# A change to a kernel

A Trainium2 kernel in raw Bass. Each change is traced through the code before it is run; then its result is given, and at the end why.

## The inputs

The reference program's inputs, by name, type and shape:

~~~text
x: float32 [16, 256, 256]
ctx_1024: float32 [16, 256, 256]
mask_BxS2_if1: int32 [16, 256]
L0_attn_w_qkv: float32 [768, 256]
L0_attn_w_proj: float32 [256, 256]
L0_attn_q_norm_w: float32 [16]
L0_attn_k_norm_w: float32 [16]
L0_xattn_Wq: float32 [256, 256]
L0_xattn_Wk: float32 [256, 256]
L0_xattn_Wv: float32 [256, 256]
L0_xattn_Wo: float32 [256, 256]
L0_ffn_routing_token: float32 [256]
L0_ffn_gamma_l: float32 [256]
L0_ffn_w1_l: float32 [128, 256]
L0_ffn_b1_l: float32 [128]
L0_ffn_w2_l: float32 [256, 128]
L0_ffn_b2_l: float32 [256]
L0_ffn_gamma_h: float32 [256]
L0_ffn_w1_h: float32 [1024, 256]
L0_ffn_b1_h: float32 [1024]
L0_ffn_w2_h: float32 [256, 1024]
L0_ffn_b2_h: float32 [256]
~~~

## The kernel

This version passes the check below. Parts that the changes do not touch are left out, as marked.

~~~python
from contextlib import ExitStack
import numpy as np
import concourse.bass as bass
from concourse import mybir
B, T, D, H = 16, 256, 256, 16
HD = D // H
P = 128
TT = T // P
C = D // P
HC = P // HD
TERMS_Q = (0, 0, 0, 1, 1, 2)
TERMS_K = (0, 1, 2, 0, 1, 0)
# ... lines 13 to 18 left out
HG = 4
NG = H // HG
NB = T // VW
PG = NG // C
# ... lines 23 to 26 left out
def build(nc, io):
# ... lines 28 to 31 left out
    with ctx:
        def sb(name, shape, dt=f32):
            return ctx.enter_context(nc.sbuf_tensor(name, shape, dt))
        def sem(name):
            return ctx.enter_context(nc.semaphore(name))
# ... lines 37 to 52 left out
        maski = sb("maski", [B, T], i32); maskf = sb("maskf", [B, T]); maskb = sb("maskb", [B, T], bf16)
        xT = sb("xT", [P, C, T]); xTp = [sb(f"xT{part}", [P, C, T], f32r) for part in ("high", "low")]
        ctxT = sb("ctxT", [P, C, T]); ctxp = [sb(f"ctx{part}", [P, C, T], f32r) for part in ("high", "low")]
        x1T = sb("x1T", [P, C, T])
        xnh = sb("xnh", [P, C, T], f32r); xnl = sb("xnl", [P, C, T], f32r)
# ... lines 58 to 61 left out
        rstd = [None] + [sb(f"rstd{a}", [P, TT]) for a in (1, 2, 3)]
        ve = [None] + [sb(f"ve{a}", [P, TT]) for a in (1, 2, 3)]
        nmean3 = sb("nmean3", [P, TT])
        xo = [None, sb("x1", [P, TT, D]), sb("x2", [P, TT, D]), sb("x3", [P, TT, D])]
        sq = sb("sq", [P, TT, 2 * D]); ss = sb("ss", [P, TT, 2 * H]); rr = sb("rr", [P, TT, 2 * H]); ms = sb("ms", [P, TT, 2 * H]); nt = sb("nt", [P, TT, 2 * H])
        qn = sb("qn", [P, TT, 2 * D]); rot = sq; qc = sb("qc", [P, TT, 2 * D]); qr = sb("qr", [P, TT, 2 * D])
        xn = sb("xn", [P, TT, D])
        part2 = sb("part2", [P, TT]); ss2 = sb("ss2", [P, TT])
        x2b = sb("x2b", [P, TT, D]); rr2 = sb("rr2", [P, TT]); ssm = sb("ssm", [P, TT])
        warm = sb("warm", [P, 1])
        minus_half = sb("minus_half", [P, TT])
        nat = [None] + [[sb(f"nat{a}{s}", [P, 3, C * T], bf16) for s in "qk"] for a in (1, 2)]
        rest = sb("rest", [P, C * T])
        stk = [None] + [[sb(f"stk{a}{s}", [K_ALL, H, T], bf16) for s in "qk"] for a in (1, 2)]
        va1 = [sb(f"va1{n}", [P, TT, H, VW]) for n in "ab"]; va2 = sb("va2", [P, TT, H, VW])
        mx3 = sb("mx3", [P, H, 3])
        mx2 = sb("mx2", [P, TT, H])
        nm = [None] + [sb(f"nm{a}", [P, TT, H]) for a in (1, 2)]
        nr = [None] + [sb(f"nr{a}", [P, TT, H]) for a in (1, 2)]
# ... lines 81 to 87 stand in the diff
        g = sb("g", [P, FCH, T])
        b2 = y[3]
        staged = pr[:, :, :].rearrange("p h t -> p (h t)")
        wqk1raw = staged[:, 0:2 * C * D].rearrange("p (c n) -> p c n", c=C)
        wv1raw = staged[:, 2 * C * D:3 * C * D].rearrange("p (c n) -> p c n", c=C)
        wk2raw, wv2raw = [staged[:, n * C * D:(n + 1) * C * D].rearrange("p (c n) -> p c n", c=C) for n in (3, 4)]
        w1raw = g[:, :, :].rearrange("p j t -> p (j t)").rearrange("p (c n) -> p c n", c=C)
        kb = nc.dram_tensor("kb", [B, T], bf16)
        bank = [ctx.enter_context(nc.psum_tensor(f"bank{i}", [P, 512], f32)) for i in range(8)]
        bankb = [bk[:, :].bitcast(bf16) for bk in bank]
        OT_BANK, FFN_BANK = 3, 4
        QK1_BANK, V_BANK = (4, 7), (None, 5, 7)
        X1T_BANK, XNT_BANK = 6, 7
        MAX_BANK = (None, 3, 7)
        PROJ_BANK = (None, 6, 7)
        SPLIT_BANK = (None, (5, 6), (6, 5))
        HIDDEN_BANK = (4, 3)
        def two(name):
            return [None, sem(name + "1"), sem(name + "2")]
        s_xhigh = sem("xT_high_ready"); s_xlow = sem("xT_low_ready"); s_whalf = sem("self_weights_halved"); s_chalf = sem("cross_weights_halved"); s_chigh = sem("ctx_high_ready"); s_clow = sem("ctx_low_ready")
        s_wqk1 = sem("wqk1_loaded"); s_wself = sem("self_weights_loaded"); s_wcross = sem("cross_weights_loaded"); s_wffn = sem("ffn_weights_loaded")
        s_const = sem("consts_ready"); s_mask = sem("keybias_step"); s_rows = sem("fixed_rows_ready")
        s_table = sem("rope_table_step"); s_scaled = sem("ffn_weights_scaled"); s_halved = sem("w1_high_ready"); s_w1 = sem("w1_halves_ready"); s_xnhigh = sem("xn_high_ready")
        s_kb = sem("keybias_stored"); s_pool = sem("pool_step")
        s_xT = sem("xT_loaded"); s_ctxT = sem("ctxT_loaded"); s_x0 = sem("x0_loaded")
        s_qk1 = sem("qk1_ready"); s_sq = sem("squares_ready"); s_ss = sem("dve_ss");
        s_qn = sem("qn_ready"); s_rot = sem("pool_rot"); s_rope = sem("rope_ready")
        s_v = two("v_ready"); s_va = two("va_ready")
        s_nat = two("nat_ready"); s_hi = two("hi_ready"); s_rest = two("dve_rest"); s_mid = two("dve_mid")
        s_split = two("split_ready"); s_stk = two("stack_loaded")
# ... lines 118 to 124 stand in the diff
        s_bn = [None] + [sem(f"dve_bn{a}") for a in (1, 2, 3)]
        s_mv = [None] + [sem(f"dve_mv{a}") for a in (1, 2, 3)]
        s_rs = [None] + [sem(f"dve_rs{a}") for a in (1, 2, 3)]
        s_ve = [None] + [sem(f"var{a}_ready") for a in (1, 2, 3)]
        s_x = [None] + [sem(f"x{a}_ready") for a in (1, 2, 3)]
        s_nm3 = sem("negated_mean3_ready"); s_x1t = sem("x1T_ready"); s_x1T = sem("x1T_copied")
        s_p2 = sem("dve_part2"); s_ss2 = sem("dve_ss2"); s_sc2 = sem("scale2_ready"); s_ssm = sem("ssm_ready"); s_xn = sem("xn_ready")
        s_xnt = sem("xnT_ready"); s_xnT = sem("xnT_low_ready"); s_x2b = sem("x2b_ready"); s_x1c = sem("x1c_ready"); s_new = sem("dve_newton")
        s_h = sem("hidden_ready"); s_g = sem("gelu_ready"); s_out = sem("out_stored"); s_warm = sem("exp_table_loaded")
        def wait(eng, s, value):
            if isinstance(value, int) and value <= 0:
                return
            eng.wait_ge(s, value)
        def wait_apart(eng, *waits):
            for s, value in waits:
                wait(eng, s, value)
        def tokens(dram, b):
            return dram[bass.ds(b, 1)].rearrange("o (t p) d -> p (o t) d", p=P)
        def dims(dram, b):
# ... lines 144 to 148 left out
        def live(b):
            return not isinstance(b, int) or 0 <= b < B
# ... lines 151 to 153 left out
        turns = [turn for i in range(B + 1) for turn in (("S", 1, i), ("S", 2, i - 1), ("T", 1, i), ("T", 2, i - 1))
                 if 0 <= turn[2] < B]
        RING = (0, 1, 2)
        def ring_bank(kind, a, b, h):
            return bank[RING[(H * turns.index((kind, a, b)) + h) % len(RING)]]
# ... lines 159 to 162 left out
                eng.wait_ge((s_mx if before == "S" else s_exp)[a0], H * b0 + tile % H + 1)
# ... lines 164 to 172 left out
        def rotate(eng, ops, b):
            for t in range(TT):
# ... lines 175 to 180 left out
                for s in range(2):
# ... lines 182 to 184 left out
                    for half in range(2):
                        last = ops.tensor_tensor(rv[:, s, :, half, :], qv[:, s, :, 1 - half, :],
                                               ropeS[:, t, s:s + 1, half * h2:(half + 1) * h2]
                                               .to_broadcast([P, H, h2]), ALU.mult)
                last.then_inc(s_rot, 1)
                eng.wait_ge(s_rot, n + 1)
                for s in range(2):
                    pairs = "p (j c d) -> p j c d"
                    last = ops.tensor_tensor(qr[:, t, s * D:(s + 1) * D].rearrange("p (c d j) -> p j c d", c=C, d=HD),
                                           qc[:, t, s * D:(s + 1) * D].rearrange(pairs, c=C, d=HD),
                                           rot[:, t, s * D:(s + 1) * D].rearrange(pairs, c=C, d=HD), ALU.add)
                last.then_inc(s_rope, 1)
        block = ctx.enter_context(nc.Block())
        @block.sync
        def _(sp):
# ... lines 200 to 217 left out
            def stacks(a, b):
                if a == 2 and (first(b) or b == B - 1):
                    sp.wait_ge(s_st[1], H * (b + 1))
                elif a == 2 or b > 1:
                    sp.wait_ge(s_st[a], H * b)
                if a == 2:
                    if first(b):
                        sp.wait_ge(s_rows, 3)
                    load(stack_of(2, b)[1][ROW_BIAS:ROW_BIAS + 1, :, :],
                         kb.ap()[bass.ds(b, 1), :].rearrange("o (h t) -> o h t", h=1).to_broadcast([1, H, T]), s_stk[2])
# ... lines 228 to 230 left out
            def maxima(a, b):
                sp.wait_ge(s_mT[a], b + 1)
                load(stack_of(a, b)[0][ROW_MAX:ROW_MAX + 3, :, :], mT[a][:, :], s_ml[a])
            def step(i):
# ... lines 235 to 240 left out
                if live(s):
                    maxima(1, s)
                if live(c):
                    maxima(2, c)
# ... lines 245 to 258 left out
        def _(pe):
            def mm(out, lhsT, rhs, start, stop, check=False):
                return nc.tensor.matmul(out, lhsT, rhs, start=start, stop=stop, skip_group_check=check)
            def tok_proj(out, src, t, w, lo, n):
                for c in range(C):
                    last = mm(out, src[:, c, t * P:(t + 1) * P], w[:, c, lo:lo + n], c == 0, c == C - 1)
                return last
            def halves_proj(out, src, t, w, low_weights=0):
                products = [(x, y, c) for x, y in ((src[0], w[0]), (src[1], w[0]), (src[0], w[1])) for c in range(C)]
                for n, (x, y, c) in enumerate(products):
                    if n == 2 * C and low_weights:
                        pe.wait_ge(s_whalf, low_weights)
                    last = mm(out, x[:, c, t * P:(t + 1) * P], y[:, c, :], n == 0, n == len(products) - 1)
                return last
            def dim_proj(out, w, lo, src):
                for c in range(C):
                    last = mm(out, w[:, c, lo:lo + P], src[:, c, :], c == 0, c == C - 1)
                return last
            def four_transposes(k, src):
                for c in range(C):
                    for t in range(TT):
                        last = nc.tensor.transpose(bank[k][:, c * T + t * P:c * T + (t + 1) * P],
                                                   src[:, t, c * P:(c + 1) * P], idf[:, :])
                return last
            def qk1(b, t):
# ... lines 284 to 289 left out
                elif t == 1 and live(b - 3):
                    pe.wait_ge(s_mT[2], b - 2)
                halves_proj(bank[QK1_BANK[t]][:, :], xTp, t, wqk1, 2 if first(b) else 0).then_inc(s_qk1, 1)
            def v1(b):
# ... lines 294 to 297 left out
                elif live(b - 1):
                    pe.wait_ge(s_rest[1], 2 * (b - 1) + 1)
                for t in range(TT):
                    last = halves_proj(bank[V_BANK[1]][:, t * D:(t + 1) * D], xTp, t, wv1)
                last.then_inc(s_v[1], 1)
# ... lines 303 to 305 left out
            def k2(b):
# ... lines 307 to 311 left out
                elif live(b - 1):
                    pe.wait_ge(s_rest[2], 2 * (b - 1) + 1)
                for m in range(C):
                    out = bank[SPLIT_BANK[2][1]][:, m * T:(m + 1) * T]
                    products = [(w, x, c) for w, x in ((wk2[0], ctxp[0]), (wk2[0], ctxp[1]), (wk2[1], ctxp[0])) for c in range(C)]
                    for n, (w, x, c) in enumerate(products):
                        last = mm(out, w[:, c, m * P:(m + 1) * P], x[:, c, :], n == 0, n == len(products) - 1)
                last.then_inc(s_nat[2], 1)
            def v2(b):
                if live(b - 1):
                    pe.wait_ge(s_y[2], b)
                elif live(b + 2):
                    pe.wait_ge(s_qn, TT * (b + 3))
                for t in range(TT):
                    last = halves_proj(bank[V_BANK[2]][:, t * D:(t + 1) * D], ctxp, t, wv2)
                last.then_inc(s_v[2], 1)
            def q2(b):
                pe.wait_ge(s_x1T, b + 1)
                for c in range(C):
                    last = dim_proj(bank[SPLIT_BANK[2][0]][:, c * T:(c + 1) * T], wq2, c * P, x1T)
                last.then_inc(s_nat[2], 1)
            def transpose_xn(b):
                pe.wait_ge(s_xn, TT * (b + 1))
                if live(b + 1):
                    pe.wait_ge(s_mT[2], b + 2)
                four_transposes(XNT_BANK, xn).then_inc(s_xnt, 1)
            def hidden(b, j):
                if j == 0:
                    if first(b):
                        pe.wait_ge(s_w1, 1)
                    pe.wait_ge(s_xnT, b + 1)
                    if live(b + 4):
                        pe.wait_ge(s_qn, TT * (b + 4) + 1)
                    else:
# ... lines 346 to 352 stand in the diff
                    pe.wait_ge(s_g, FCH * b + j - 1)
                out = bank[HIDDEN_BANK[j % 2]][:, 0:T]
                products = [(w, x, c) for w, x in ((w1h, xnh), (w1h, xnl), (w1l, xnh)) for c in range(C)]
                for n, (w, x, c) in enumerate(products):
                    last = mm(out, w[:, c, j * P:(j + 1) * P], x[:, c, :], n == 0, n == len(products) - 1)
                last.then_inc(s_h, 1)
            def transpose_qk1(b):
                pe.wait_ge(s_rope, TT * (b + 1))
                pe.wait_ge(s_va[1], b + 1)
                four_transposes(SPLIT_BANK[1][0], qr[:, :, 0:D]).then_inc(s_nat[1], 1)
                if live(b - 2):
                    pe.wait_ge(s_rest[2], 2 * (b - 1))
                wait(pe, s_rest[1], 2 * b)
                four_transposes(SPLIT_BANK[1][1], qr[:, :, D:2 * D]).then_inc(s_nat[1], 1)
            def scores(a, b, h):
                if h == 0:
                    if a == 1 and b <= 1:
                        pe.wait_ge(s_rows, 3 * (b + 1))
                    pe.wait_ge(s_stk[a], 16 * NSTK[a] * (b + 1))
                wait_ring(pe, "S", a, b, h)
                out = ring_bank("S", a, b, h)
                q, kk = stack_of(a, b)
                on_pe = a in MASKED_ON_PE
                if on_pe:
                    blocks = out[:, 0:3 * P].rearrange("p (k t) -> p k t", k=3)
                    mm(blocks[:, 0:3:2, :], idb[:, :], cmaskb[:, :, :], True, False, True)
                mm(out[:, 0:P], q[0:K_MAX, h, 0:P], kk[0:K_MAX, h, 0:P], not on_pe, not on_pe, True)
                mm(out[:, P:3 * P], q[0:K_MAX, h, P:T], kk[0:K_MAX, h, :], not on_pe, True, True)\
                    .then_inc(s_s[a], 1)
            def transpose_max(a, b):
                pe.wait_ge(s_mp[a], b + 1)
                if a == 2:
                    pe.wait_ge(s_va[2], b + 1)
                else:
# ... lines 387 to 394 stand in the diff
            def scores_t(a, b, h):
                if h == 0:
                    pe.wait_ge(s_ml[a], 16 * (b + 1))
                wait_ring(pe, "T", a, b, h)
                out = ring_bank("T", a, b, h)
                q, kk = stack_of(a, b)
                mm(out[:, 0:T], kk[0:K_ALL, h, 0:P], q[0:K_ALL, h, :], True, True)
                mm(out[:, T:3 * P], kk[0:K_ALL, h, P:T], q[0:K_ALL, h, P:T], True, True).then_inc(s_st[a], 1)
            def values(a, b, gr):
                pe.wait_ge(s_prob[a], H * b + HG * (gr + 1))
                if gr == 0:
                    pe.wait_ge(s_va[a], b + 1)
# ... lines 407 to 426 stand in the diff
                    pe.wait_ge(s_wcross, 16 * N_CROSS)
                if a == 1:
                    if live(b + 1):
                        pe.wait_ge(s_rest[1], 2 * (b + 2))
                    else:
                        pe.wait_ge(s_rest[2], 2 * b)
                else:
                    if live(b + 3):
                        pe.wait_ge(s_qn, TT * (b + 4))
                    else:
                        wait(pe, s_xnT, b)
                pe.wait_ge(s_onT[a], C * (b + 1))
                for t in range(TT):
                    last = tok_proj(bank[PROJ_BANK[a]][:, t * D:(t + 1) * D], onT[a], t, (None, wo1, wo2)[a], 0, D)
                last.then_inc(s_o[a], 1)
            def ffn_out(b, t, j):
                if t == 0 and j == 0:
                    pe.wait_ge(s_g, FCH * (b + 1))
                last = mm(bank[FFN_BANK][:, t * D:(t + 1) * D], g[:, j, t * P:(t + 1) * P], w2[:, j, :],
                          j == 0, j == FCH - 1)
                if t == TT - 1 and j == FCH - 1:
                    last.then_inc(s_o[3], 1)
# ... lines 449 to 454 left out
            def step(i):
# ... lines 456 to 461 left out
                if live(f):
                    add(OUT2_AT[0], values, 2, f, NG - 1)
# ... lines 464 to 493 left out
                if live(s):
                    for gr in range(NG - 1):
                        add(HG * gr + VALUES_AFTER, values, 1, s, gr)
                phase((lambda h: scores_t(1, s, h)) if live(s) else None, others)
                others = {}
                if live(s):
                    add(K2_AT, k2, s)
                    add(OUT1_AT[0], values, 1, s, NG - 1)
# ... lines 502 to 505 left out
                if live(s):
                    add(OUT1_AT[1], out_proj, 1, s)
                if live(i + 2):
                    add(V1_AT, v1, i + 2)
                if live(c):
                    for gr in range(NG - 1):
                        add(HG * gr + VALUES_AFTER, values, 2, c, gr)
                phase((lambda h: scores_t(2, c, h)) if live(c) else None, others)
            pe.wait_ge(s_whalf, 1)
            pe.wait_ge(s_const, 1)
            iterations(step)
        @block.scalar
        def _(act):
            def copy(out, in_):
                return nc.scalar.activation(out, in_, ACT.Copy)
            def copy_v(a, b):
                act.wait_ge(s_v[a], b + 1)
                wait(act, s_pv[a], NG * (b - 1) if a == 1 else NG * b)
                copy(values_of(a, b)[:, :, :, 0:HD], bank[V_BANK[a]][:, :].rearrange("p (t h d) -> p t h d", t=TT, h=H))\
# ... lines 525 to 542 stand in the diff
                copy_dims(x1T, X1T_BANK).then_inc(s_x1T, 1)
            def copy_xn(b):
                act.wait_ge(s_xnt, b + 1)
                wait(act, s_h, FCH * b)
                copy_dims(xnh, XNT_BANK).then_inc(s_xnhigh, 1)
            def high_ctx(b):
                act.wait_ge(s_ctxT, 16 * (b + 1))
                wait(act, s_v[2], b)
                copy(ctxp[0][:, :, :], ctxT[:, :, :]).then_inc(s_chigh, 1)
            def high_x(b):
                act.wait_ge(s_xT, 16 * (b + 1))
                wait(act, s_v[1], b)
                copy(xTp[0][:, :, :], xT[:, :, :]).then_inc(s_xhigh, 1)
            def exponential(a, b, h):
                act.wait_ge(s_st[a], H * b + h + 1)
                if h >= 2 * HG:
                    act.wait_ge(s_pv[a], NG * b + h // HG - 1)
                elif a == 1:
                    wait(act, s_pv[2], NG * (b - 1) - 2 + h // HG + 1)
                    wait(act, s_pv[1], NG * b)
                elif live(b + 1):
                    act.wait_ge(s_pv[1], NG * (b + 1) + 3 + h // HG)
                else:
                    act.wait_ge(s_pv[2], NG * (b - 1) + 3 + h // HG)
                nc.scalar.activation(pr[:, h % (2 * HG), :], ring_bank("T", a, b, h)[:, 0:3 * P], ACT.Exp, scale=HD ** -0.5)\
                    .then_inc(s_exp[a], 1)
            def gelu(b, j):
                act.wait_ge(s_h, FCH * b + j + 1)
                if j == 0:
                    if first(b):
                        act.wait_ge(s_wffn, 16 * N_FFN)
                        act.wait_ge(s_w1, 1)
                    wait(act, s_o[3], b)
                nc.scalar.activation(g[:, j, :], bank[HIDDEN_BANK[j % 2]][:, 0:T], ACT.Gelu, bias=b1[:, j:j + 1])\
                    .then_inc(s_g, 1)
            def load_ffn():
                load(w1raw[:, :, 0:LIGHT * P], io["w1h"].rearrange(chunks, p=P), s_wffn)
                load(w1raw[:, :, LIGHT * P:FCH * P], io["w1l"].rearrange(chunks, p=P), s_wffn)
                load(w2[:, 0:LIGHT, :], io["w2h"].rearrange(chunks, p=P), s_wffn)
                load(w2[:, LIGHT, :], io["w2l"], s_wffn)
                load(b1[:, 0:LIGHT], io["b1h"], s_wffn)
                load(b1[:, LIGHT:FCH], io["b1l"], s_wffn)
                load(gam[:, :, :], io["gam"], s_wffn)
# ... lines 586 to 598 stand in the diff
                        gelu(l, j)
                wait(act, s_warm, i + 2)
                nc.scalar.activation(warm[:, :], minus_half[:, 0:1], ACT.Exp).then_inc(s_warm, 1)
                if first(i + 1):
                    high_x(i + 2)
                if live(i + 1):
                    high_part(1, i + 1, 0, 0)
                    high_part(1, i + 1, 1, 1)
                if first(i + 1):
                    stack_keys(i + 1, 0)
                    squares(i + 2, 0)
                    squares(i + 2, 1)
                    stack_keys(i + 1, 1)
                    stack_keys(i + 1, 2)
                if live(c):
                    copy_v(2, c)
                if live(i + 2) and not first(i + 1):
                    high_x(i + 2)
                if live(s):
# ... lines 618 to 642 stand in the diff
                if first(i + 1):
                    act.wait_ge(s_stk[1], 16 * NSTK[1])
                    load_ffn()
            def squares(b, t):
                act.wait_ge(s_qk1, TT * b + t + 1)
                wait(act, s_ss, TT * b)
                wait(act, s_rope, TT * b)
                nc.scalar.activation(sq[:, t, :], bank[QK1_BANK[t]][:, :], ACT.Square).then_inc(s_sq, 1)
            def high_part(a, b, s, nth):
                act.wait_ge(s_nat[a], 2 * b + nth + 1)
                wait(act, s_stk[a], 16 * NSTK[a] * b)
                copy(nat[a][s][:, 0, :], bank[SPLIT_BANK[a][s]][:, :]).then_inc(s_hi[a], 1)
            def load(dst, src, s):
                act.dma_start(dst, src).then_inc(s, 16)
            def stack_keys(b, part):
                act.wait_ge((s_hi, s_mid, s_split)[part][1], 2 * b + 2)
                for r in range(len(TERMS_K)):
                    if TERMS_K[r] == part:
                        load(stack_of(1, b)[1][r * HD:(r + 1) * HD, :, :], nat[1][1][:, part, :], s_stk[1])
# ... lines 662 to 667 left out
        def _(dve):
            V = nc.vector
            def take_rest(a, b, s, nth):
# ... lines 671 to 674 left out
                elif a == 1:
                    wait(dve, s_split[2], 2 * (b - 1))
                elif live(b + 1):
# ... lines 678 to 680 left out
                V.tensor_tensor(rest[:, :], bank[SPLIT_BANK[a][s]][:, :], n[:, 0, :], ALU.subtract)\
# ... lines 682 to 692 left out
            def maxima(a, b, between):
                for h in range(H):
                    if h in between:
                        between[h]()
                    scored = ring_bank("S", a, b, h)
                    dve.wait_ge(s_s[a], H * b + h + 1)
                    if a in MASKED_ON_PE:
                        V.tensor_reduce(mx3[:, h, :], scored[:, 0:3 * P].rearrange("p (k t) -> p k t", k=3),
                                        AX.X, ALU.max, negate=True).then_inc(s_mx[a], 1)
                        continue
                    for t, lo, hi in ((0, 0, P), (1, P, 3 * P)):
                        masked = scored[:, lo:hi]
                        last = V.tensor_tensor_reduce(out=masked, in0=masked, in1=cm[:, 2 * P - (hi - lo):2 * P],
                                                      scale=1.0, scalar=-3e38, op0=ALU.add, op1=ALU.max,
                                                      accum_out=mx2[:, t, h:h + 1])
                    last.then_inc(s_mx[a], 1)
            def max_parts(a, b):
                dve.wait_ge(s_mx[a], H * (b + 1))
                if a in MASKED_ON_PE:
                    V.tensor_copy(nm[a][:, 0, :], mx3[:, :, 0])
                    V.tensor_tensor(nm[a][:, 1, :], mx3[:, :, 1], mx3[:, :, 2], ALU.min).then_inc(s_nm[a], 1)
                else:
                    V.tensor_scalar(nm[a][:, :, :], mx2[:, :, :], -1.0, None, ALU.mult).then_inc(s_nm[a], 1)
                dve.wait_ge(s_nm[a], 4 * b + 1)
                wait(dve, s_mt[a], b)
                V.tensor_copy(mp[a][:, :, 0, :], nm[a][:, :, :]).then_inc(s_nm[a], 1)
                dve.wait_ge(s_nm[a], 4 * b + 2)
                V.tensor_tensor(nr[a][:, :, :], nm[a][:, :, :], mp[a][:, :, 0, :], ALU.subtract).then_inc(s_nm[a], 1)
                dve.wait_ge(s_nm[a], 4 * b + 3)
                V.tensor_copy(mp[a][:, :, 1, :], nr[a][:, :, :]).then_inc(s_nm[a], 1)
                dve.wait_ge(s_nm[a], 4 * b + 4)
                V.tensor_tensor(mp[a][:, :, 2, :], nr[a][:, :, :], mp[a][:, :, 1, :], ALU.subtract).then_inc(s_mp[a], 1)
            def max_t(a, b):
# ... lines 726 to 735 stand in the diff
                elif a == 1 and live(b - 1):
                    dve.wait_ge(s_on[1], n - C)
                    dve.wait_ge(s_onT[1], n - C)
                elif a == 2 and live(b + 1):
                    dve.wait_ge(s_on[1], n + C)
                    dve.wait_ge(s_onT[1], n + C)
# ... lines 742 to 750 stand in the diff
                V.tensor_tensor(on[:, pair, :].rearrange("p (k g d) -> p g k d", g=PG, d=HD), o[:, :, :, 0:HD],
                                rden[a][:, groups, :].rearrange("p g (k o) -> p g k o", o=1)
                                .to_broadcast([P, PG, NB, HD]), ALU.mult).then_inc(s_on[a], 1)
                dve.wait_ge(s_on[a], n)
                wait(dve, s_o[a], b)
                V.transpose(onT[a][:, pair, :], on[:, pair, :]).then_inc(s_onT[a], 1)
            def add_residual(a, b, k, resid):
                dve.wait_ge(s_o[a], b + 1)
                wait(dve, s_x[a], TT * b)
                V.tensor_tensor(y[a][:, :, :], bank[k][:, :].rearrange("p (t d) -> p t d", t=TT), resid[:, :, :], ALU.add)\
                    .then_inc(s_y[a], 1)
            def statistics(a, b):
                dve.wait_ge(s_y[a], b + 1)
                for t in range(TT):
                    V.bn_stats(st[a][:, t, :], y[a][:, t, :]).then_inc(s_bn[a], 1)
                wait(dve, s_rs[a], b)
                if a == 2:
                    wait(dve, s_p2, b)
                for t in range(TT):
                    dve.wait_ge(s_bn[a], TT * b + t + 1)
                    V.bn_aggr(mv[a][:, t, :], st[a][:, t, :]).then_inc(s_mv[a], 1)
            def layer_norm(a, b):
# ... lines 773 to 776 left out
                elif a == 2:
# ... lines 778 to 813 left out
            def scale_qk(b, t):
                dve.wait_ge(s_new, NEWTON * (b + 1))
                wait(dve, s_rope, TT * b)
                V.tensor_tensor(qn[:, t, :].rearrange("p (h d) -> p h d", d=HD),
                                bank[QK1_BANK[t]][:, :].rearrange("p (h d) -> p h d", d=HD),
                                rr[:, t, :].rearrange("p (h o) -> p h o", o=1).to_broadcast([P, 2 * H, HD]),
                                ALU.mult).then_inc(s_qn, 1)
            def scale_w1():
                dve.wait_ge(s_wffn, 16 * N_FFN)
                for c in range(C):
                    for which, lo, hi in ((0, 0, LIGHT * P), (1, LIGHT * P, FCH * P)):
                        w = w1raw[:, c, lo:hi]
                        V.tensor_scalar(w, w, gam[:, which, c:c + 1], None, ALU.mult)\
                            .then_inc(s_scaled, 1)
                V.tensor_tensor(b2sum[:, :], b2[:, 0, :], b2[:, 1, :], ALU.add).then_inc(s_scaled, 1)
                dve.wait_ge(s_scaled, N_SCALED)
                V.tensor_copy(w1h[:, :, :], w1raw).then_inc(s_halved, 1)
                dve.wait_ge(s_halved, 1)
                V.tensor_tensor(w1l[:, :, :], w1raw, w1h[:, :, :].bitcast(f32), ALU.subtract).then_inc(s_w1, 1)
            def low_xn(b):
                dve.wait_ge(s_xnhigh, b + 1)
                wait(dve, s_h, FCH * b)
                V.tensor_tensor(xnl[:, :, :], bank[XNT_BANK][:, :].rearrange("p (c t) -> p c t", c=C),
                                xnh[:, :, :].bitcast(f32), ALU.subtract).then_inc(s_xnT, 1)
            def step(i):
                s, c, f, l = i, i - 1, i - 2, i - 3
                def scaled(t):
                    if live(i + 1) and not first(i):
# ... lines 842 to 859 stand in the diff
                def residual_cross():
                    if live(f):
                        dve.wait_ge(s_x1c, f + 1)
                        add_residual(2, f, PROJ_BANK[2], x1c)
                def max_rows():
                    if live(s):
                        max_t(1, s)
                def statistics_cross():
                    if live(f):
                        statistics(2, f)
                if live(c):
                    maxima(2, c, {RESID2_AT: residual_cross, MAXT_AT: max_rows, STAT2_AT: statistics_cross})
                    max_parts(2, c)
                else:
                    residual_cross()
                    max_rows()
                    statistics_cross()
                if live(f):
                    layer_norm(2, f)
                if live(c):
# ... lines 880 to 889 stand in the diff
                    low_xn(f)
                if live(l):
                    dve.wait_ge(s_x2b, l + 1)
                    add_residual(3, l, FFN_BANK, x2b)
# ... lines 894 to 900 stand in the diff
                    layer_norm(3, l)
                if live(i + 2):
                    roots_qk(i + 2)
                if live(s):
                    dve.wait_ge(s_x0, 16 * (s + 1))
                    add_residual(1, s, PROJ_BANK[1], x0)
                    statistics(1, s)
                if live(i + 2):
# ... lines 909 to 918 stand in the diff
                    scale_qk(i + 2, 1)
                    halve_cross()
            def halves(raw, parts, count):
                V.tensor_copy(parts[0][:, :, :], raw).then_inc(s_whalf, 1)
                dve.wait_ge(s_whalf, count + 1)
                V.tensor_tensor(parts[1][:, :, :], raw, parts[0][:, :, :].bitcast(f32), ALU.subtract).then_inc(s_whalf, 1)
            def halve_cross():
                dve.wait_ge(s_wcross, 16 * N_CROSS)
                for n, (w, raw) in enumerate(((wk2, wk2raw), (wv2, wv2raw))):
                    V.tensor_copy(w[0][:, :, :], raw).then_inc(s_chalf, 1)
                    dve.wait_ge(s_chalf, 2 * n + 1)
                    V.tensor_tensor(w[1][:, :, :], raw, w[0][:, :, :].bitcast(f32), ALU.subtract).then_inc(s_chalf, 1)
            dve.wait_ge(s_wqk1, 16)
            halves(wqk1raw, wqk1, 0)
            dve.wait_ge(s_kb, 16)
            V.tensor_copy(maskf[:, :], maski[:, :]).then_inc(s_mask, 1)
            dve.wait_ge(s_mask, 1)
            V.tensor_scalar(maskf[:, :], maskf[:, :], 0.0, None, ALU.is_equal).then_inc(s_mask, 1)
            dve.wait_ge(s_mask, 2)
            V.tensor_scalar(maskb[:, :], maskf[:, :], BIG, None, ALU.mult).then_inc(s_mask, 1)
            dve.wait_ge(s_wself, 16 * N_SELF)
            halves(wv1raw, wv1, 2)
            for t in range(TT):
                for s in range(2):
                    for half in range(2):
                        d = slice(half * h2, (half + 1) * h2)
# ... lines 945 to 950 left out
        def _(pool):
            G = nc.gpsimd
# ... lines 953 to 992 left out
            def mask_probs(a, b, between):
                for h in range(H):
# ... lines 995 to 997 left out
                    slot = pr[:, h % (2 * HG), :].rearrange("p (k t) -> p k t", t=P)[:, 0:3:2, :]
# ... lines 999 to 1054 left out
                G.memset(v[:, :, :, :], 0.0).then_inc(s_pool, 1)
            pool.wait_ge(s_pool, 6)
            for m in (idf, idb):
                G.affine_select(out=m[:, :], in_=m[:, :], compare_op=ALU.not_equal, fill=1.0, base=0,
                                pattern=[[-1, P]], channel_multiplier=1)
            for diag, n in ((cmask[:, 1, :], 1), (cmaskb[:, :, :], 2)):
                G.affine_select(out=diag, in_=diag, compare_op=ALU.is_ge, fill=BIG, base=0,
                                pattern=[[0, 2], [-1, P]][2 - n:], channel_multiplier=1)
            for v in (*va1, va2):
                last = G.memset(v[:, :, :, HD:HD + 1], 1.0)
            last.then_inc(s_const, 1)
            iterations(step)
MASKED_ON_PE = (1, 2)
VALUES_AFTER = 7
X1T_AT, OUT2_AT, Q2_AT = 1, (3, 11), 4
HIDDEN_AT = (6, 6, 8, 8, 11, 11, 14, 14, 16)
QKT_AT, MAX1_AT, V2_AT = 2, 4, 6
FFN0_AT = (3, 5, 7, 8, 9, 10, 11, 12, 13)
MAX2_AT, XNT_AT = 5, 12
# ... lines 1074 to 1081 stand in the diff
N_SELF, N_CROSS, N_FFN = 3, 5, 8
N_SCALED = 2 * C + 1
def kernel(**inputs):
    import numpy as _np
    import concourse.bacc as _bacc
    from concourse import mybir as _mybir
    from concourse.bass_utils import run_bass_kernel_spmd as _run
    a = {k: _np.asarray(v) for k, v in inputs.items()}
    half = HD // 2
    freqs = _np.float32(32.0) ** (-_np.arange(0, HD, 2, dtype=_np.float32) / _np.float32(HD))
    angle = _np.arange(T, dtype=_np.float32)[:, None] * freqs[None, :].astype(_np.float32)
    def by_pairs(w):
        return w.reshape(D, HC, C, HD).transpose(0, 2, 3, 1).reshape(D, D)
    def by_blocks(w):
        return w.reshape(C, PG, HG, HD, D).transpose(0, 2, 1, 3, 4).reshape(D, D)
    arrays = {
        "x": a["x"], "xT": a["x"].transpose(0, 2, 1), "ctxT": a["ctx_1024"].transpose(0, 2, 1),
        "mask": a["mask_BxS2_if1"],
        "wqk1": a["L0_attn_w_qkv"][:2 * D].T, "wv1": a["L0_attn_w_qkv"][2 * D:].T, "wo1": by_blocks(a["L0_attn_w_proj"].T),
        "wq2": by_pairs(a["L0_xattn_Wq"]), "wk2": by_pairs(a["L0_xattn_Wk"]), "wv2": a["L0_xattn_Wv"], "wo2": by_blocks(a["L0_xattn_Wo"]),
        "w1h": a["L0_ffn_w1_h"].T, "w1l": a["L0_ffn_w1_l"].T, "w2h": a["L0_ffn_w2_h"].T, "w2l": a["L0_ffn_w2_l"].T,
        "b1h": a["L0_ffn_b1_h"].reshape(FCH - 1, P).T, "b1l": a["L0_ffn_b1_l"].reshape(1, P).T,
# ... lines 1104 to 1114 left out
    io["out"] = nc.dram_tensor("out_x", (B, T, D), _mybir.dt.float32, kind="ExternalOutput").ap()
# ... lines 1116 to 1118 left out
~~~

## The check

Each version is built for the chip and then run in the instruction-level simulator with its race detector on. The run must end, and the outputs must be finite and agree with the reference within bounds. A version can fail by a data race, a semaphore race, a deadlock, NaN or inf, wrong values, a read of memory that it has not written, or a refusal by the build. The simulator fills memory that was never written with NaN and refuses most reads of bytes that still belong to an earlier tile.

## Change 1, to the kernel above

~~~diff
--- before.py
+++ after.py
@@ -81,7 +81,7 @@
         mp = [None] + [sb(f"mp{a}", [P, TT, 3, H], bf16) for a in (1, 2)]
         mT = [None] + [sb(f"mT{a}", [3 * H, T], bf16) for a in (1, 2)]
         pr = sb("pr", [P, 2 * HG, 3 * P])
-        oT = sb("oT", [P, NG, T]); tok = sb("tok", [P, NG, T])
+        tok = sb("tok", [P, NG, T])
         rden = [None] + [sb(f"rden{a}", [P, NG, NB]) for a in (1, 2)]
         on = sb("on", [P, C, T])
         onT = [None] + [sb(f"onT{a}", [P, C, T]) for a in (1, 2)]
@@ -118,7 +118,7 @@
         s_s = two("scores_ready"); s_mx = two("max_ready"); s_nm = two("dve_nm"); s_mp = two("maxparts_ready")
         s_mt = two("maxT_ready"); s_mT = two("maxT_copied"); s_ml = two("max_loaded")
         s_st = two("scoresT_ready"); s_exp = two("exp_ready"); s_prob = two("probs_ready")
-        s_pv = two("out_ready"); s_oT = two("outT_copied"); s_tok = two("outtok_ready")
+        s_pv = two("out_ready"); s_tok = two("outtok_ready")
         s_rd = two("dve_rden"); s_on = two("on_ready"); s_onT = two("onT_ready")
         s_o = [None, sem("proj1_ready"), sem("proj2_ready"), sem("ffn_ready")]
         s_y = [None] + [sem(f"dve_y{a}") for a in (1, 2, 3)]
@@ -346,7 +346,7 @@
                         wait(pe, s_y[3], b)
                 elif j == 1:
                     if live(b + 1):
-                        pe.wait_ge(s_oT[2], NG * (b + 2))
+                        pe.wait_ge(s_tok[2], NG * (b + 2))
                     else:
                         wait(pe, s_g, FCH * b)
                 else:
@@ -387,8 +387,8 @@
                     if live(b - 3):
                         pe.wait_ge(s_g, FCH * (b - 3) + LIGHT)
                     if live(b - 2):
-                        pe.wait_ge(s_oT[2], NG * (b - 1))
-                    wait(pe, s_oT[1], NG * b)
+                        pe.wait_ge(s_tok[2], NG * (b - 1))
+                    wait(pe, s_tok[1], NG * b)
                 for t in range(TT):
                     last = nc.tensor.transpose(bankb[MAX_BANK[a]][0:3 * H, t * P:(t + 1) * P], mp[a][:, t, :, :], idb[:, :])
                 last.then_inc(s_mt[a], 1)
@@ -407,20 +407,26 @@
                     if a == 1:
                         pe.wait_ge(s_mT[1], b + 1)
                     elif live(b + 1):
-                        pe.wait_ge(s_oT[1], NG * (b + 2))
+                        pe.wait_ge(s_tok[1], NG * (b + 1) + 3)
                     elif live(b - 2):
                         pe.wait_ge(s_g, FCH * (b - 1))
+                elif gr == 1:
+                    if a == 2 and live(b + 1):
+                        pe.wait_ge(s_tok[1], NG * (b + 2))
+                    elif a == 2:
+                        pe.wait_ge(s_tok[2], NG * b)
                 else:
-                    pe.wait_ge(s_oT[a], NG * b + gr)
+                    pe.wait_ge(s_tok[a], NG * b + gr - 1)
                 v = values_of(a, b)
+                lo = T * (gr % 2)
                 for key in range(2):
                     for j in range(HG):
                         h = HG * gr + j
                         out = bank[OT_BANK][VW * j:VW * (j + 1), :]
                         if key == 0:
-                            mm(out[:, 0:T], v[:, 0, h, :], pr[:, h % (2 * HG), 0:T], True, False, True)
+                            mm(out[:, lo:lo + T], v[:, 0, h, :], pr[:, h % (2 * HG), 0:T], True, False, True)
                         else:
-                            last = mm(out[:, P:T], v[:, 1, h, :], pr[:, h % (2 * HG), T:3 * P], False, True, True)
+                            last = mm(out[:, lo + P:lo + T], v[:, 1, h, :], pr[:, h % (2 * HG), T:3 * P], False, True, True)
                 last.then_inc(s_pv[a], 1)
             def out_proj(a, b):
                 if first(b):
@@ -525,18 +531,6 @@
                     .then_inc(s_va[a], 1)
             def copy_dims(dst, k):
                 return copy(dst[:, :, :], bank[k][:, :].rearrange("p (c t) -> p c t", c=C))
-            def copy_group(a, b, gr):
-                act.wait_ge(s_pv[a], NG * b + gr + 1)
-                pair = gr // PG
-                if a == 1 and live(b - 2):
-                    act.wait_ge(s_tok[2], C * (b - 2) + pair + 1)
-                elif a == 1 and live(b - 1):
-                    act.wait_ge(s_tok[1], C * (b - 1) + pair + 1)
-                elif a == 2 and live(b + 1):
-                    act.wait_ge(s_tok[1], C * (b + 1) + pair + 1)
-                elif a == 2:
-                    act.wait_ge(s_tok[2], C * (b - 1) + pair + 1)
-                copy(oT[:, gr, :], bank[OT_BANK][:, 0:T]).then_inc(s_oT[a], 1)
             def copy_x1(b):
                 act.wait_ge(s_x1t, b + 1)
                 wait(act, s_nat[2], 2 * b)
@@ -586,13 +580,8 @@
                 load(b2[:, :, :], io["b2"].rearrange("(o s) d -> o s d", o=1).to_broadcast([P, 2, D]), s_wffn)
             def step(i):
                 s, c, f, l = i, i - 1, i - 2, i - 3
-                if live(f):
-                    copy_group(2, f, NG - 2)
                 if live(c):
                     copy_x1(c)
-                if live(f):
-                    copy_group(2, f, NG - 1)
-                if live(c):
                     high_part(2, c, 0, 1)
                 for j in range(FCH):
                     if live(l):
@@ -618,25 +607,17 @@
                     high_ctx(s)
                 for h in range(H):
                     if live(s):
-                        if h % HG == 0 and h >= 2 * HG:
-                            copy_group(1, s, h // HG - 2)
                         exponential(1, s, h)
                     if h == COPY_XN_AT and live(f):
                         copy_xn(f)
                 for h in range(H):
                     if live(s):
-                        if h == COPY1_AT[0]:
-                            copy_group(1, s, NG - 2)
-                        if h == COPY1_AT[1]:
+                        if h == HIGH2_AT:
                             high_part(2, s, 1, 0)
-                        if h == COPY1_AT[2]:
-                            copy_group(1, s, NG - 1)
                     for t in range(TT):
                         if h == SQ_AT[t] and live(i + 2) and not first(i + 1):
                             squares(i + 2, t)
                     if live(c):
-                        if h % HG == 0 and h >= 2 * HG:
-                            copy_group(2, c, h // HG - 2)
                         exponential(2, c, h)
                     if h == COPY_V1_AT and live(i + 2):
                         copy_v(1, i + 2)
@@ -726,10 +707,9 @@
                 dve.wait_ge(s_mt[a], b + 1)
                 wait(dve, s_ml[a], 16 * b)
                 V.tensor_copy(mT[a][:, :], bankb[MAX_BANK[a]][0:3 * H, 0:T]).then_inc(s_mT[a], 1)
-            def normalise_pair(a, b, pair):
-                n = C * b + pair + 1
-                groups = slice(PG * pair, PG * (pair + 1))
-                dve.wait_ge(s_oT[a], NG * b + PG * (pair + 1))
+            def blocks(a, b, gr):
+                n = C * b + gr // PG + 1
+                dve.wait_ge(s_pv[a], NG * b + gr + 1)
                 if a == 1 and live(b - 2):
                     dve.wait_ge(s_on[2], n - 2 * C)
                     dve.wait_ge(s_onT[2], n - 2 * C)
@@ -742,9 +722,12 @@
                 elif a == 2:
                     dve.wait_ge(s_on[2], n - C)
                     dve.wait_ge(s_onT[2], n - C)
-                V.transpose(tok[:, groups, :].rearrange("p g t -> p (g t)"),
-                            oT[:, groups, :].rearrange("p g t -> p (g t)")).then_inc(s_tok[a], 1)
-                dve.wait_ge(s_tok[a], n)
+                lo = T * (gr % 2)
+                V.transpose(tok[:, gr, :], bank[OT_BANK][:, lo:lo + T]).then_inc(s_tok[a], 1)
+            def normalise_pair(a, b, pair):
+                n = C * b + pair + 1
+                groups = slice(PG * pair, PG * (pair + 1))
+                dve.wait_ge(s_tok[a], NG * b + PG * (pair + 1))
                 o = tok[:, groups, :].rearrange("p g (k w) -> p g k w", w=VW)
                 V.reciprocal(rden[a][:, groups, :], o[:, :, :, HD]).then_inc(s_rd[a], 1)
                 dve.wait_ge(s_rd[a], n)
@@ -842,18 +825,23 @@
                         scale_qk(i + 1, t)
                 def normalise_cross():
                     if live(f):
+                        blocks(2, f, 3)
                         normalise_pair(2, f, 1)
+                def blocks_cross():
+                    if live(f):
+                        blocks(2, f, 2)
                 def split_cross_q():
                     if live(c):
                         split(2, c, 0, 1)
                 if live(s):
-                    maxima(1, s, {QN_AT[0]: lambda: scaled(0), QN_AT[1]: lambda: scaled(1),
+                    maxima(1, s, {BLOCKS2_AT: blocks_cross, QN_AT[0]: lambda: scaled(0), QN_AT[1]: lambda: scaled(1),
                                   NORM2_AT: normalise_cross, SPLITQ_AT: split_cross_q})
                     max_parts(1, s)
                 else:
                     scaled(0)
                     scaled(1)
                     split_cross_q()
+                    blocks_cross()
                     normalise_cross()
                 if starting(i + 1):
                     rotate(dve, V, i + 1)
@@ -880,10 +868,14 @@
                     max_t(2, c)
                 if live(i + 1):
                     split(1, i + 1, 0, 0)
+                if live(s):
+                    blocks(1, s, 0)
                 if live(f):
                     scale2(f)
                 if live(i + 1):
                     split(1, i + 1, 1, 1)
+                if live(s):
+                    blocks(1, s, 1)
                 if first(i):
                     scale_w1()
                 if live(f):
@@ -894,7 +886,9 @@
                     statistics(3, l)
                 if live(s):
                     normalise_pair(1, s, 0)
+                    blocks(1, s, 2)
                     take_rest(2, s, 1, 0)
+                    blocks(1, s, 3)
                     normalise_pair(1, s, 1)
                     split_rest(2, s, 1, 0)
                 if l == B - 1:
@@ -909,10 +903,13 @@
                     newton(i + 2, 0)
                 if live(s):
                     layer_norm(1, s)
+                if live(c):
+                    blocks(2, c, 0)
                 if live(i + 2):
                     newton(i + 2, 1)
                     newton(i + 2, 2)
                 if live(c):
+                    blocks(2, c, 1)
                     normalise_pair(2, c, 0)
                 if first(i + 1):
                     scale_qk(i + 2, 0)
@@ -1074,8 +1071,8 @@
 FFN1_AT = (0, 1, 2, 3, 4, 6, 8, 9, 10)
 K2_AT, OUT1_AT, QK1_AT, V1_AT = 1, (3, 9), (3, 9), 13
 COPY_XN_AT, COPY_V1_AT = 13, 15
-COPY1_AT, SQ_AT = (0, 3, 3), (5, 10)
-QN_AT, NORM2_AT, SPLITQ_AT, RESID2_AT, MAXT_AT, STAT2_AT = (1, 2), 5, 6, 1, 3, 6
+HIGH2_AT, SQ_AT = 3, (5, 10)
+BLOCKS2_AT, QN_AT, NORM2_AT, SPLITQ_AT, RESID2_AT, MAXT_AT, STAT2_AT = 0, (1, 2), 5, 6, 1, 3, 6
 RSTD3_AT, RSTD1_AT = 3, 13
 NSTK = (None, 2 * len(TERMS_Q), 2 * len(TERMS_Q) + 1)
 NEWTON = 3 + 3 * 3
~~~

### Trace

1. The hunks in order.
- Buffers: `oT` is dropped; `tok [P, NG, T]` stays.
- Semaphores: `s_oT` is dropped; `s_tok` now counts groups (NG per batch) instead of pairs.
- `hidden` j == 1 (bank 3) waits on `s_tok[2]`.
- `transpose_max(1, b)` (bank 3) waits on `s_tok[2]` and `s_tok[1]`.
- `values`: new waits on `s_tok`; output goes to half `lo = T * (gr % 2)` of bank 3.
- ACT: `copy_group` and its six calls go; `HIGH2_AT` replaces `COPY1_AT[1]`.
- DVE: new `blocks(a, b, gr)` transposes half a bank into `tok[:, gr, :]`; `normalise_pair` waits for PG more groups.
- DVE step: `blocks` calls are placed; constants `BLOCKS2_AT = 0`, `HIGH2_AT = 3`.

2. Sizes. H = 16, HG = 4, so NG = 4. HD = 16, P = 128, D = 256 give C = 2 and PG = 2. Four heads at `VW * j` fill the bank's partitions with VW = 32, and `v[:, 0, h, :]` is VW wide. Each head fills one quadrant. `lo` is 0 or 256, so `lo + T` reaches 512 fp32, the end of the 2 KiB bank. No access is out of bounds.

3. Is the new operand legal? `V.transpose(tok[:, gr, :], bank[OT_BANK][:, lo:lo + T])` has one fp32 PSUM input [128, 256] and an fp32 SBUF output of the same shape. VectorE may read PSUM, and both dimensions divide by 32. The old call flattened `oT[:, groups, :]` and transposed 32×32 blocks over groups; a block never crossed a group, since T = 256 is a multiple of 32. The same values land in `tok`. Legality and values close.

4. Does `start=True` in one half damage the other? The Trainium skill's PSUM page says a `first_mm` clears the bits, not the data, over the bank × quadrants written. For gr = 1, key 0 runs at columns 256:512 for four quadrants, then key 1 adds at 384:512. Group 0's accumulation has already closed, so only its finished data remains. Accumulation within each group is intact.

5. Byte reuse of `tok`. `blocks(1, b, 0)` waits for `s_on[2] >= n - 2C`. At b = 5, n = 11, so the wait is 7 = 2·3 + 1: pair 0 of (2, 3), the previous reader. `blocks(2, b, 0)` waits `s_on[1] >= n + C`: at b = 4, n = 9, wait 11 = pair 0 of (1, 5). Both match. `normalise_pair` waits `NG * b + PG * (pair + 1)`; for b = 0 these are 2 and 4, the two groups of each pair. Closed.

6. Byte reuse of bank 3. `values(1, b, 2)` waits `s_tok[1] >= 4b + 1`: group 0 has been read, so half 0 is free. Group 3 waits 4b + 2, so group 1 has been read. `values(2, b, 0)` waits `s_tok[1] >= 4(b+1) + 3`: groups 0 to 2 of (1, b+1) are out, and group 2 held half 0. gr = 1 waits 4(b+2), which frees half 1. For b = 15, gr = 1 waits `s_tok[2] >= 60`, all of (2, 14). `transpose_max(1, b)` waits for every group of both previous turns, and `hidden` j = 1 waits `s_tok[2] >= 4(b+2)`, all of (2, b+1). No byte is overwritten before its read.

7. Can the queues block each other? In T1, PE issues groups 0, 1, 2 of (1, s) near h = 7, 11, 15. Group 2 needs `blocks(1, s, 0)`, which stands before `add_residual(3, l, ...)`. Group 3, at T2 h = 3, needs `blocks(1, s, 1)`, also before it. `values(2, c, 0)`, at T2 h = 7, needs `blocks(1, s, 2)`, which stands after `add_residual(3, ...)`. That waits for `ffn_out`, whose placement calls are left out; `FFN1_AT` stands beside `MAX2_AT, XNT_AT`, and its last index is 10, so T1 placement would finish it in time. This reading rests on the constants' grouping.

8. Further down, `values(2, c, 2)` at h = 15 needs `blocks(2, c, 0)`, after `layer_norm(1, s)`. That needs `out_proj(1, s)` at h = 9 and possibly the step named by `RSTD1_AT = 13`. `exponential(2, c, 12)` needs `s_pv[2] >= 4c + 2`, delivered at h = 11. None of these needs h = 15. `blocks(2, f, 2)` at DVE h = 0 needs the previous T2's group 2. `blocks(2, f, 3)` at h = 5 needs PE's S1 position 3. The else branch calls `blocks_cross()` before `normalise_cross()`. No cycle shows in the printed lines.

9. Bank occupancy, not bytes. Before, `pe.wait_ge(s_oT[a], NG * b + gr)` held group gr until the copy of group gr − 1 was finished, so PE never wrote bank 3 during a read. What now keeps `values(1, b, 1)` apart from `blocks(1, b, 0)`? The `gr == 1` branch has no wait for a == 1. The only one is `pe.wait_ge(s_prob[a], H * b + HG * (gr + 1))`, that is `s_prob[1] >= 16b + 8`, which concerns ACT and Pool. `blocks(1, b, 0)` waits `s_pv[1] >= 4b + 1`, set by group 0. After that, the DVE read of bank 3 columns 0:256 and the PE write of columns 256:512 are unordered in both directions.

10. Is it only the first pair of groups? Group 2 waits `s_tok[1] >= 4b + 1`, leaving the read of group 1 (columns 256:512) open while PE writes 0:256. Group 3 waits 4b + 2, leaving the read of group 2 open. `values(2, b, 0)` waits 4(b+1) + 3, leaving the read of (1, b+1) group 3 open. Each is one step short of bank exclusivity.

11. Do disjoint columns excuse it? All 128 partitions are read by the transpose and all four quadrants written by the matmuls. The PSUM page says TensorE writing and VectorE reading one bank × quadrant together raise `PSUM_COLLISION` even at disjoint columns, with the reader mostly getting wrong data. Only another quadrant or bank is safe. Half a bank is neither.

12. Could another chain order them by accident? `exponential(1, b, h)` for h ≥ 8 waits `s_pv[1]`, a PE count, not a DVE one. `scores_t` passes through `wait_ring`, whose printed line uses `s_mx` or `s_exp`. At T1 h = 11 the tile three back is a T tile, so it gives ACT order. DVE at `blocks(1, s, 0)` has already passed its S maxima, so `s_mx` does not cover the transpose. Nothing printed makes PE see that particular `s_tok` increment before group 1.

13. Weighing. Bytes, accumulation, operands and tok counts hold, and no deadlock shows. The fault is the unordered pair on bank 3, VectorE transpose of one half against TensorE writes to the other, first open at `values(1, 0, 1)` against `blocks(1, 0, 0)` and repeated in every batch. The forecast is a PSUM bank conflict reported by the race detector. The doubt is whether the detector judges by bank or by bytes, since by bytes the halves are properly guarded.

Verdict before the run: it fails with a data race (chance of passing: 35 in 100).

### Result

The version failed with a data race.

~~~text
PsumBankConflict: PSUM bank conflict (core 0): PE WRITE(bank3) and the earlier DVE READ(bank3) both use PSUM bank 3, partitions 0-31, and nothing orders them: the earlier instruction is DVE instruction #108 and engine PE is only synchronized with DVE instructions through #104.
Prior Instruction I-11650 : DVE StreamTranspose wait:S[out_ready1]>=1 out=[dt.float32@tok_set:[[1024, 128], [1, 256]]] in=[dt.float32@bank3_set:[[512, 128], [1, 256]]]  update:S[outtok_ready1]++1
Current Instruction I-1059 :  PE Matmult wait:S[probs_ready1]>=8 out=[dt.float32@bank3_set+256:[[512, 32], [1, 256]]] in=[dt.float32@pr_set+1536:[[3072, 128], [1, 256]], dt.float32@va1a_set+128:[[1024, 128], [1, 32]]] start_tensor_calc=True stop_tensor_calc=False tile_size=(128, 32) tile_position=(0, 0) 
~~~

## Trying a fix

Steps 9 to 11 found it: PE I-1059, waiting only `probs_ready1>=8`, writes bank3+256 beside DVE #108's read; PE knows DVE only through #104. Every handover of bank 3 from a `blocks` transpose to PE needs the last `s_tok`. Stricter waits need earlier `blocks` calls, notably before `split_cross_q` and `layer_norm(1, s)`.

~~~diff
--- before.py
+++ after.py
@@ -408,14 +408,9 @@
                         pe.wait_ge(s_mT[1], b + 1)
                     elif live(b + 1):
-                        pe.wait_ge(s_tok[1], NG * (b + 1) + 3)
+                        pe.wait_ge(s_tok[1], NG * (b + 2))
                     elif live(b - 2):
                         pe.wait_ge(s_g, FCH * (b - 1))
-                elif gr == 1:
-                    if a == 2 and live(b + 1):
-                        pe.wait_ge(s_tok[1], NG * (b + 2))
-                    elif a == 2:
-                        pe.wait_ge(s_tok[2], NG * b)
                 else:
-                    pe.wait_ge(s_tok[a], NG * b + gr - 1)
+                    pe.wait_ge(s_tok[a], NG * b + gr)
                 v = values_of(a, b)
                 lo = T * (gr % 2)
@@ -841,6 +836,6 @@
                     scaled(0)
                     scaled(1)
+                    blocks_cross()
                     split_cross_q()
-                    blocks_cross()
                     normalise_cross()
                 if starting(i + 1):
@@ -881,4 +876,6 @@
                 if live(f):
                     low_xn(f)
+                if live(s):
+                    blocks(1, s, 2)
                 if live(l):
                     dve.wait_ge(s_x2b, l + 1)
@@ -887,5 +884,4 @@
                 if live(s):
                     normalise_pair(1, s, 0)
-                    blocks(1, s, 2)
                     take_rest(2, s, 1, 0)
                     blocks(1, s, 3)
@@ -894,4 +890,6 @@
                 if l == B - 1:
                     layer_norm(3, l)
+                if live(c):
+                    blocks(2, c, 0)
                 if live(i + 2):
                     roots_qk(i + 2)
@@ -904,6 +902,4 @@
                 if live(s):
                     layer_norm(1, s)
-                if live(c):
-                    blocks(2, c, 0)
                 if live(i + 2):
                     newton(i + 2, 1)
~~~

Each group now waits until every earlier transpose of bank 3 has finished, and each transpose already waits for its matmuls, so the bank has one user at a time. The new risk is a deadlock. Moving `blocks(2, c, 0)` frees group 1 before the normalisation that likely needs Pool's head 13; `blocks_cross` moves ahead of the wait on `q2`. Pool's placement and some DVE waits are left out, so a cycle there remains possible, though passing is likelier. Chance of passing: 80 in 100.

The patched version passed the check.

The run confirms that the stricter counts cure the conflict and that no deadlock shows; it was not made on a chip. The patch gives up overlapping one half's read with the other half's write, so the `lo` halves remain without that use. The cause's "need earlier `blocks` calls" is a guess at left-out waits in `split_cross_q` and `layer_norm`. The run does not show that the three moves were needed.

## Why change 1 failed

The PSUM page of the Trainium skill decides it: TensorE and VectorE may not use one bank × quadrant at once, whatever the columns. Before the change, `pe.wait_ge(s_oT[a], NG * b + gr)` held each group after the first of a turn behind the copy of the previous one. The fault is real on a chip: the page measures `PSUM_COLLISION` and mostly wrong read data when two such accesses overlap. This kernel was not run on one.

The trace in hindsight. The forecast was right, by the real cause. Steps 9 to 11 decided it, and they hold. The counts in steps 5 and 6 recompute: 7, 11, and 60 for (2, 14). The result settles step 13's doubt: the detector judges by bank, since it objects to columns that do not overlap. Steps 7 and 8 rested partly on left-out placements of `ffn_out` and of the statistics root; the failing run stopped at the conflict and does not settle whether a deadlock lay behind it. Step 10's further pairs are not named by the message, but the patched version's waits order all of them.

To carry over. When a change splits one PSUM bank into column halves so that two of TensorE, VectorE and ScalarE may work in it, check that the waits still order every pair of accesses by different engines to one bank and quadrant, reads against reads included, since byte-level reuse counts alone can all be right.
